# A change to a kernel

A Trainium2 kernel in raw Bass. Each change is traced through the code before it is run; then its result is given, and at the end why.

## The inputs

From the reference program:

~~~python
kernel_name = 'mk_sandwich_d2_jaxref_r8_e1aa6a'
~~~

The reference program's inputs, by name, type and shape:

~~~text
L0_attn_x: float32 [2, 1024, 512]
L0_attn_w_q: float32 [512, 512]
L0_attn_w_k: float32 [512, 512]
L0_attn_w_v: float32 [512, 512]
L0_attn_w_o: float32 [512, 512]
L0_ffn_gate_w: int32 [1376, 512]
L0_ffn_gate_s: float32 [1376, 1]
L0_ffn_up_w: int32 [1376, 512]
L0_ffn_up_s: float32 [1376, 1]
L0_ffn_down_w: int32 [512, 1376]
L0_ffn_down_s: float32 [512, 1]
L1_attn_Wqkv: float32 [512, 544]
L1_attn_Wo: float32 [512, 512]
L1_ffn_W: float32 [512, 512]
L1_ffn_b: float32 [512]
L1_ffn_A: float32 [8, 512, 16]
L1_ffn_B: float32 [8, 16, 512]
L1_ffn_p_scores: float32 [8]
~~~

## The kernel

This version passes the check below. Parts that the changes do not touch are left out, as marked.

~~~python
from contextlib import ExitStack
import numpy as np
import concourse.bass as bass
from concourse import mybir
F32 = mybir.dt.float32
F32R = mybir.dt.float32r
BF16 = mybir.dt.bfloat16
I32 = mybir.dt.int32
ALU = mybir.AluOpType
ACT = mybir.ActivationFunctionType
AX = mybir.AxisListType
P = 128
BATCH, SEQ, D = 2, 1024, 512
TOK = BATCH * SEQ
NT = TOK // P
DC = D // P
BLK = 512
NB = TOK // BLK
TB = BLK // P
HEADS, HD = 32, 16
GH = 4
NG = HEADS // GH
ITS = BATCH * NG
HALF = 512
KT = SEQ // P
QT = HALF // P
SCALE = HD ** -0.5
FF = 1376
FT = -(-FF // P)
# ... lines 30 to 35 stand in the diff
MAIN = HD * len(Q_PARTS)
ALIBI = 9
SHIFT = 3
def widths(causal, half):
    out = []
    for kt in range(KT):
        first = kt * P - half * HALF
        if causal and first >= HALF:
            break
        diagonal = causal and first >= 0
        out.append((first if diagonal else 0, diagonal))
    return out
def settle(engine, passed):
    engine.sem_inc(passed, 1)
# ... lines 50 to 53 left out
class Norm:
    def __init__(self, sb, ps, sems, tag, buffers=2):
# ... lines 56 to 63 left out
        self.tp = ps(f"tp{tag}", [P, 2, DC, P], F32)
# ... lines 65 to 68 left out
    def parts(self, nb, c, cols=slice(0, BLK)):
        b = nb % self.buffers
        return self.high[:, b, c, cols], self.low[:, b, c, cols]
def load_block(sp, n, x, nb, free=None):
# ... lines 73 to 78 left out
def norm_vector(dve, n, nb):
# ... lines 80 to 92 left out
    for i in range(TB):
        dve.tensor_scalar(n.xn[:, i, :], n.x[:, nb % 2, i, :], n.mv[:, i, 0:1], n.rstd[:, i:i + 1],
                          ALU.subtract, ALU.mult).then_inc(n.normed, 1)
# ... lines 96 to 98 left out
def norm_turn(pe, n, ident, nb):
    for i in range(TB):
# ... lines 101 to 104 left out
        for c in range(DC):
            ins = pe.transpose(n.tp[:, i % 2, c, :], n.xn[:, i, c * P:(c + 1) * P], ident[:, :])
        ins.then_inc(n.turned, 1)
# ... lines 108 to 120 left out
class Weights:
    def __init__(self, sb, sems, tag, aps):
# ... lines 123 to 126 left out
        for k, ap in aps.items():
            shape = [P, ap.shape[0] // P, ap.shape[1]]
            self.raw[k] = sb(f"{k}_raw{tag}", shape, F32)
            self.high[k], self.low[k] = (sb(f"{k}_{x}{tag}", shape, F32R) for x in ("high", "low"))
# ... lines 131 to 137 left out
    def split_low(self, dve, keys):
        for k in keys:
            dve.wait_ge(self.high_out, self.order.index(k) + 1)
            dve.tensor_tensor(self.low[k][:, :, :], self.raw[k][:, :, :], self.high[k][:, :, :].bitcast(F32),
                              ALU.subtract).then_inc(self.ready, 1)
    def count(self, k):
        return self.order.index(k) + 1
    def parts(self, k, c, cols):
        return self.high[k][:, c, cols], self.low[k][:, c, cols]
class Residual:
    def __init__(self, sb, sems, tag):
# ... lines 149 to 154 left out
        self.stored = sems("x_stored")
def residual_vector(dve, r, y, t):
# ... lines 157 to 166 left out
    dve.tensor_scalar(r.yn[:, t % 2, :], y, r.mv[:, 0:1], r.rstd[:, :], ALU.subtract,
                      ALU.mult).then_inc(r.normed, 1)
# ... lines 169 to 174 left out
def store_block(sp, r, n, out, nb):
    sp.wait_ge(r.added, TB * (nb + 1))
    if nb:
        sp.wait_ge(r.stored, 16 * nb)
    sp.dma_start(out[BLK * nb:BLK * (nb + 1), :].rearrange("(t p) d -> p t d", p=P), n.x[:, nb % 2, :, :]
                 ).then_inc(r.stored, 16)
def project(nc, sb, ps, sems, tag, x, ident, w_aps, outputs, constants=()):
    n_out = len(outputs)
    splits = [u for u, o in enumerate(outputs) if o[0] == "split"]
    vs = [u for u, o in enumerate(outputs) if o[0] == "v"]
    ns, nv = len(splits), len(vs)
    n = Norm(sb, ps, sems, tag)
    parts = sb(f"parts{tag}", [P, ns, 3, BLK], BF16)
    rest = sb(f"rest{tag}", [P, ns, BLK], F32)
    vout = sb(f"vout{tag}", [P, TB, D if nv == TB else outputs[vs[0]][3]], F32)
    w = Weights(sb, sems, tag, w_aps)
    acc = ps(f"acc_ps{tag}", [P, 6, BLK], F32)
    made = sems("product_made")
# ... lines 193 to 199 stand in the diff
        q, b = (u - 6, nb) if u >= 6 else (n_out + u - 6, nb - 1)
        return (rest_out, b * ns + splits.index(q) + 1) if q in splits else (v_out, b * nv + vs.index(q) + 1)
    with nc.Block() as block:
        @block.sync
        def _(sp):
            for dst, src in constants:
                sp.dma_start(dst, src).then_inc(const_loaded, 16)
            load_block(sp, n, x, 0)
            w.load(sp)
            load_block(sp, n, x, 1)
            def store(nb, first):
                for u, o in enumerate(outputs):
                    if u in splits:
                        s = splits.index(u)
                        sp.wait_ge(low_out, nb * ns + s + 1)
                        src = parts[o[3]:o[3] + o[4], s, :, :]
                    else:
# ... lines 217 to 230 stand in the diff
                for s in which:
                    u = splits[s]
                    o = outputs[u]
                    rows = slice(o[3], o[3] + o[4])
                    dve.wait_ge(hi_out, nb * ns + s + 1)
                    if nb:
                        dve.wait_ge(low_out, (nb - 1) * ns + s + 1)
                    dve.scalar_tensor_tensor(out=rest[rows, s, :], in0=acc[rows, u % 6, :], scalar=o[5],
                                             in1=parts[rows, s, 0, :], op0=ALU.mult, op1=ALU.subtract
# ... lines 240 to 244 left out
            for nb in range(NB):
                if nb < NB - 1:
                    norm_vector(dve, n, nb + 1)
                rests(nb, range(0, 4))
                if nb < NB - 1:
# ... lines 250 to 252 left out
        def _(pool):
            with pool.Fori(0, NB) as nb:
                for s, u in enumerate(splits):
                    o = outputs[u]
                    rows = slice(o[3], o[3] + o[4])
# ... lines 258 to 260 left out
                    settle(pool, passed)
                    pool.tensor_copy(parts[rows, s, 1, :], rest[rows, s, :]).then_inc(mid_out, 1)
                    pool.wait_ge(mid_out, nb * ns + s + 1)
                    pool.tensor_tensor(parts[rows, s, 2, :], rest[rows, s, :], parts[rows, s, 1, :],
                                       ALU.subtract).then_inc(low_out, 1)
                    if o[4] < P:
                        pool.wait_ge(low_out, nb * ns + s + 1)
                        settle(pool, passed)
        @block.scalar
        def _(act):
            def copies(nb, us, first):
                for u in us:
# ... lines 273 to 279 stand in the diff
                                       scale=o[5]).then_inc(hi_out, 1)
                    elif o[4]:
                        act.activation(vout[:, :, :], acc[:, u % 6, 0:TB * o[3]].rearrange(
                            "p (t c) -> p t c", t=TB), ACT.Copy).then_inc(v_out, 1)
                    else:
                        act.activation(vout[:, vs.index(u), :], acc[:, u % 6, :], ACT.Copy).then_inc(v_out, 1)
            norm_root(act, n, 0)
            w.split_high(act, w.order[:1])
            norm_high(act, n, 0)
            w.split_high(act, w.order[1:])
            for nb in range(NB):
                if nb < NB - 1:
                    norm_root(act, n, nb + 1)
                copies(nb, range(0, 4), nb == 0)
                if nb < NB - 1:
                    norm_high(act, n, nb + 1)
                copies(nb, range(4, n_out), nb == 0)
        @block.tensor
        def _(pe):
            def products(nb, us, first):
                for u in us:
                    o = outputs[u]
                    if first:
                        pe.wait_ge(w.ready, w.count(o[1]))
                    old = bank_free(u, nb, first)
                    if old:
                        pe.wait_ge(*old)
                    bank = acc[:, u % 6, :]
                    if u in splits:
                        for c in range(DC):
                            ins = split_product(pe, bank, w.parts(o[1], c, slice(o[2], o[2] + P)), n.parts(nb, c),
                                                c == 0, c == DC - 1)
                    else:
                        for k, t in enumerate(range(TB) if o[4] else [vs.index(u)]):
                            for c in range(DC):
                                ins = split_product(pe, bank[:, k * o[3]:(k + 1) * o[3]],
                                                    n.parts(nb, c, slice(t * P, (t + 1) * P)),
                                                    w.parts(o[1], c, slice(o[2], o[2] + o[3])),
                                                    c == 0, c == DC - 1)
                    ins.then_inc(made, 1)
            if constants:
                pe.wait_ge(const_loaded, 16 * len(constants))
            norm_turn(pe, n, ident, 0)
            for nb in range(NB):
                pe.wait_ge(n.ready, TB * (nb + 1))
                products(nb, range(0, 4), nb == 0)
# ... lines 326 to 332 stand in the diff
    kh = 1 if causal else GH
    qst = sb(f"q_stack{tag}", [rows, 3, 2, GH, HALF], BF16)
    kst = sb(f"k_stack{tag}", [rows, 3, kh, SEQ], BF16)
    vload = sb(f"v_load{tag}", [P, KT, kh, HD], F32)
    vone = sb(f"v_ones{tag}", [P, KT, kh, 2 * HD], F32)
    probs = sb(f"probs{tag}", [P, 16, HALF], F32)
    maxes = sb(f"maxes{tag}", [P, 2, GH * QT], F32)
    mrow = sb(f"mrow{tag}", [GH * QT, P], F32)
    mneg = sb(f"mneg{tag}", [GH * QT, P], F32)
    mrest = sb(f"mrest{tag}", [GH * QT, P], F32)
    mparts = sb(f"mparts{tag}", [GH * QT, 3, P], BF16)
    s_ps = ps(f"s_ps{tag}", [P, 2, SEQ], F32)
    st_ps = ps(f"st_ps{tag}", [P, 3, HALF], F32)
    o_ps = ps(f"o_ps{tag}", [P, HALF], F32)
    stacks, v_in, v_set, fixed = sems("stacks_loaded"), sems("v_loaded"), sems("v_spread"), sems("fixed_rows")
    scored, maxed = sems("row_scores_ready"), sems("row_max_ready")
    st_made, st_used = sems("key_scores_ready"), sems("key_scores_used")
# ... lines 350 to 369 stand in the diff
    def is_last(it, k=1):
        return isinstance(it, int) and it >= ITS - k
    def bank_of(n):
        return n % 3
    skipped = where[("max", 1, 0)]
    def taken(it, n):
        return 1 + n_takes * it + n + 1 - (1 if is_last(it) and n >= skipped else 0)
    def used_before(it, n):
# ... lines 378 to 381 left out
        return taken(it, m)
    def max_take(n):
        group, half = n
        if half == 1:
            return taken(group, where[("max", 0, 0)])
        if isinstance(group, int) and group == 0:
            return 1
        return taken(group - 1, where[("max", 1, 0)])
    ring = 4
    n_loads = 16 * (3 * len(Q_PARTS) + (2 if causal else 0))
    loop = range(1, ITS - 3)
    assert len(loop) % 3 == 0 and n_steps % ring == 0
# ... lines 394 to 398 left out
        for it in range(ITS - 3, ITS):
            body(it, it % 3, True)
    def key_width(half, qt):
        return (half * QT + qt + 1) * P if causal else SEQ
    with nc.Block() as block:
        @block.sync
        def _(sp):
            def load_stacks(it, buf):
                for r, (a, b) in enumerate(zip(Q_PARTS, K_PARTS)):
                    dst = slice(HD * r, HD * r + HD)
                    for half in range(2):
                        sp.dma_start(qst[dst, buf, half, :, :], qparts(a, it, half)).then_inc(stacks, 16)
                    sp.dma_start(kst[dst, buf, :, :], kparts(b, it)).then_inc(stacks, 16)
                if causal:
                    for half in range(2):
                        sp.dma_start(qst[MAIN:top, buf, half, :, :], bias_q(it, half)).then_inc(stacks, 16)
            def load_v(it):
                sp.dma_start(vload[:, :, :, :].rearrange("p k h d -> p k (h d)"), vrows(it)).then_inc(v_in, 16)
            def max_rows(n, half, buf):
                sp.wait_ge(m_parts, n + 1)
                for p in range(SHIFT):
                    sp.dma_start(qst[top + p:top + p + 1, buf, half, :, :].rearrange(
                        "r h (q c) -> r (h q) c", c=P), mparts[:, p, :]).then_inc(m_rows, 16)
            def body(it, buf, before):
                if before:
                    sp.wait_ge(st_made, 1 + n_takes * it)
                if not is_last(it, 2):
                    sp.wait_ge(stacks, n_loads * (it + 2))
                    settle(sp, sp_passed)
                    load_stacks(it + 2, (buf + 2) % 3)
                if not is_last(it):
                    sp.wait_ge(v_set, it + 2)
                    settle(sp, sp_passed)
                    load_v(it + 1)
                max_rows(2 * it + 1, 1, buf)
                if not is_last(it):
                    max_rows(2 * it + 2, 0, (buf + 1) % 3)
            for buf in range(3):
                for h in range(kh):
                    sp.dma_start(kst[MAIN:rows, buf, h, :], fixed_k[ALIBI - bias_rows:, :]).then_inc(fixed, 16)
# ... lines 439 to 446 left out
        def _(pool):
            def spread(it, before):
                pool.wait_ge(v_in, 16 * (it + 1))
                if before:
                    pool.wait_ge(pv_done, n_steps * it)
                    settle(pool, passed)
                pool.tensor_copy(vone[:, :, :, 0:HD], vload[:, :, :, :]).then_inc(v_set, 1)
            def split_max(n, turned, before):
                pool.wait_ge(st_used, max_take(turned))
                settle(pool, passed)
                pool.tensor_scalar(mneg[:, :], mrow[:, :], -1.0, None, ALU.mult).then_inc(m_neg, 1)
                pool.wait_ge(m_neg, n + 1)
                if before:
                    pool.wait_ge(m_rows, 16 * SHIFT * n)
                    settle(pool, passed)
# ... lines 462 to 465 left out
                settle(pool, passed)
# ... lines 467 to 469 left out
            def body(it, before, last):
                spread(it, before)
                split_max(2 * it + 1, (it, 1), True)
                if not last:
# ... lines 474 to 482 left out
        def _(act):
            def body(it, before, last):
                for n, (kind, i, h) in enumerate(takes):
                    if kind == "max" and last and i == 1:
                        continue
                    act.wait_ge(st_made, taken(it, n))
                    if kind == "max":
                        act.wait_ge(m_neg, 2 * it + 1 + i)
                        act.activation(mrow[:, :], st_ps[0:GH * QT, bank_of(n), 0:P],
                                       ACT.Copy).then_inc(st_used, 1)
                        continue
                    first = steps[i][2]
                    if h == 0 and (before or i >= ring):
                        act.wait_ge(pv_done, n_steps * it + i - ring + 1)
                    act.activation(probs[:, (i % ring) * GH + h, first:HALF], st_ps[:, bank_of(n), first:HALF],
                                   ACT.Exp).then_inc(st_used, 1)
            act.wait_ge(st_made, 1)
            act.activation(mrow[:, :], st_ps[0:GH * QT, 2, 0:P], ACT.Copy).then_inc(st_used, 1)
# ... lines 501 to 503 left out
            body(ITS - 1, True, True)
        @block.vector
        def _(dve):
            def maximum(group, n, half, qt, h):
                dve.wait_ge(scored, 2 * GH * QT * group + n + 1)
                dve.reduce_max(maxes[:, half, h * QT + qt:h * QT + qt + 1],
                               s_ps[:, n % 2, 0:key_width(half, qt)], AX.X).then_inc(maxed, 1)
# ... lines 511 to 516 stand in the diff
                        if n == half * GH * QT:
                            dve.wait_ge(st_made, max_take((it, half)))
                        maximum(it + 1, n, half, qt, h)
                    if i == 0 and before:
# ... lines 521 to 526 stand in the diff
            body(0, False, False)
            with dve.Fori(1, ITS - 1) as it:
                body(it, True, False)
            body(ITS - 1, True, True)
            copy_o(ITS - 1, 1)
        @block.tensor
        def _(pe):
            def row_scores(group, buf, n, half, qt, h):
                if not (isinstance(group, int) and group == 0 and n < 2):
                    pe.wait_ge(maxed, 2 * GH * QT * group + n - 1)
                q = qst[0:top, buf, half, h, qt * P:(qt + 1) * P]
# ... lines 538 to 547 stand in the diff
            def turn_max(group, half, bank):
                pe.wait_ge(maxed, 2 * GH * QT * group + (half + 1) * GH * QT)
# ... lines 550 to 562 stand in the diff
                ins.then_inc(pv_done, 1)
            def body(it, buf, before):
# ... lines 565 to 571 stand in the diff
                    spacing = -(-len(units) // 2)
                    for h in range(GH):
                        n = where[("exp", i, h)]
# ... lines 575 to 584 stand in the diff
                                row_scores(it + 1, (buf + 1) % 3, *unit)
                            units = units[spacing:]
                    if i == 0 and before:
# ... lines 588 to 594 stand in the diff
            pe.wait_ge(stacks, n_loads)
            pe.wait_ge(v_set, 1)
            pe.wait_ge(fixed, 16 * 3 * kh)
            for half in range(2):
                for n, (_, qt, h) in enumerate(row_units[half]):
                    row_scores(0, 0, half * GH * QT + n, half, qt, h)
                if half == 0:
                    turn_max(0, 0, 2)
            run(pe, body)
            values(ITS - 1, n_steps - 1)
def output(nc, sb, ps, sems, tag, x, x_out, ident, ot, wo_ap):
# ... lines 606 to 612 left out
    a_ps = ps(f"a_ps{tag}", [P, 2, NG, P], F32)
    b_ps = ps(f"b_ps{tag}", [P, 2, DC, P], F32)
    y_ps = ps(f"y_ps{tag}", [P, 2, D], F32)
    x_loaded, turned, inverted, scaled = sems("x_loaded"), sems("o_turned"), sems("sums_inverted"), sems("o_scaled")
    back, high_out, ready, made = sems("o_turned_back"), sems("ohT_ready"), sems("oT_ready"), sems("y_made")
    with nc.Block() as block:
        @block.sync
        def _(sp):
            w.load(sp)
            for nb in range(NB + 1):
                if nb < NB:
                    if nb:
                        sp.wait_ge(x_loaded, 16 * nb)
                    if nb >= 2:
                        sp.wait_ge(r.stored, 16 * (nb - 1))
                    sp.dma_start(xt[:, nb % 2, :, :], x[BLK * nb:BLK * (nb + 1), :].rearrange(
                        "(t p) d -> p t d", p=P)).then_inc(x_loaded, 16)
                if nb:
                    sp.wait_ge(r.added, TB * nb)
                    if nb > 1:
                        sp.wait_ge(r.stored, 16 * (nb - 1))
                    sp.dma_start(x_out[BLK * (nb - 1):BLK * nb, :].rearrange("(t p) d -> p t d", p=P),
                                 xt[:, (nb - 1) % 2, :, :]).then_inc(r.stored, 16)
            sp.wait_ge(r.stored, 16 * NB)
        @block.tensor
        def _(pe):
            def turn(t):
                if t >= 2:
                    pe.wait_ge(scaled, t - 1)
                for g in range(NG):
                    ins = pe.transpose(a_ps[:, t % 2, g, :], ot(t // (SEQ // P), g, t % (SEQ // P)), ident[:, :])
                ins.then_inc(turned, 1)
            turn(0)
            for t in range(NT):
# ... lines 647 to 649 left out
                for c in range(DC):
                    ins = pe.transpose(b_ps[:, t % 2, c, :], on[:, c * P:(c + 1) * P], ident[:, :])
                ins.then_inc(back, 1)
# ... lines 653 to 659 left out
                for c in range(DC):
                    ins = split_product(pe, y_ps[:, t % 2, :], (onh[:, c, :], onl[:, c, :]),
                                        w.parts("wo", c, slice(0, D)), c == 0, c == DC - 1)
                ins.then_inc(made, 1)
        @block.vector
        def _(dve):
            def scale(t):
                dve.wait_ge(turned, t + 1)
                sums = a_ps[:, t % 2, :, :].rearrange("p g (h c) -> p (g h) c", h=GH)
# ... lines 669 to 672 left out
                dve.tensor_tensor(on[:, :].rearrange("p (h c) -> p h c", c=HD), sums[:, :, 0:HD],
                                  recip[:, :].rearrange("p (h a) -> p h a", a=1).broadcast_to([P, HEADS, HD]),
                                  ALU.mult).then_inc(scaled, 1)
# ... lines 676 to 690 left out
        def _(act):
# ... lines 692 to 701 left out
        def _(pool):
# ... lines 703 to 706 left out
def gated_ffn(nc, sb, ps, sems, tag, x, x_out, ident, gate_w, gate_s, up_w, up_s, down_w, down_s):
    n, r = Norm(sb, ps, sems, tag, buffers=1), Residual(sb, sems, tag)
    HW = FF // 2
    land = sb(f"land{tag}", [P, 2, HW], I32)
    wg, wu = ([sb(f"w{k}_{x_}{tag}", [P, DC, FF], F32R) for x_ in ("high", "low")] for k in "gu")
# ... lines 712 to 719 left out
    g_ps = ps(f"g_ps{tag}", [P, BLK], F32)
    u_ps = ps(f"u_ps{tag}", [P, BLK], F32)
    y_ps = ps(f"y_ps{tag}", [P, TB, D], F32)
# ... lines 723 to 733 left out
    for j, k in enumerate(frows):
        pieces.append((down_w[j * P:j * P + k, :], wd[0][0:k, j, :], wd[1][0:k, j, :]))
    def landing(i):
        src = pieces[i][0]
        return land[0:src.shape[0], i % 2, 0:src.shape[1]]
    def slots(b):
        return range(n_gate_up + 2 * b, min(n_gate_up + 2 * b + 2, len(pieces)))
    with nc.Block() as block:
        @block.sync
        def _(sp):
            load_block(sp, n, x, 0)
            for i in range(len(pieces)):
# ... lines 746 to 748 left out
                if i == 4:
                    for dst, src in ((sg, gate_s), (su, up_s), (ds, down_s)):
                        sp.dma_start(dst[:, :], src).then_inc(s_loaded, 16)
            load_block(sp, n, x, 1)
            for nb in range(NB):
                store_block(sp, r, n, x_out, nb)
                if nb + 2 < NB:
                    load_block(sp, n, x, nb + 2, (r.stored, 16 * (nb + 1)))
            sp.wait_ge(r.stored, 16 * NB)
        @block.gpsimd
        def _(pool):
# ... lines 760 to 762 left out
        def _(act):
# ... lines 764 to 771 left out
            for nb in range(NB):
                for j, k in enumerate(frows):
# ... lines 774 to 784 left out
                if nb < NB - 1:
# ... lines 786 to 790 left out
        def _(dve):
# ... lines 792 to 794 left out
            def scaled(t):
                if t >= 2:
                    dve.wait_ge(r.added, t - 1)
                dve.tensor_tensor(r.yn[:, t % 2, :], y_ps[:, t % TB, :], ds[:, :], ALU.mult).then_inc(y_scaled, 1)
# ... lines 799 to 805 left out
            for nb in range(NB):
                for j, k in enumerate(frows):
# ... lines 808 to 812 left out
                    dve.scalar_tensor_tensor(out=h[0:k, :], in0=u_ps[0:k, :], scalar=su[0:k, j:j + 1],
                                             in1=silu[0:k, :], op0=ALU.mult, op1=ALU.mult).then_inc(h_out, 1)
# ... lines 815 to 819 left out
                if nb < NB - 1:
# ... lines 821 to 826 left out
        def _(pe):
            def down(nb, j):
# ... lines 829 to 834 left out
                for i in range(TB):
                    cols = slice(i * P, (i + 1) * P)
                    ins = split_product(pe, y_ps[:, i, :], (hh[0:k, c % 2, cols], hl[0:k, c % 2, cols]),
                                        (wd[0][0:k, j, :], wd[1][0:k, j, :]), j == 0, j == FT - 1)
                ins.then_inc(y_made, 1)
            norm_turn(pe, n, ident, 0)
            for nb in range(NB):
                pe.wait_ge(n.ready, TB * (nb + 1))
                for j, k in enumerate(frows):
                    c = nb * FT + j
                    for w, bank, old, made in ((wg, g_ps, silu_out, g_made), (wu, u_ps, h_out, u_made)):
# ... lines 846 to 849 left out
                        for d in range(DC):
                            cols = slice(j * P, j * P + k)
                            ins = split_product(pe, bank[0:k, :], (w[0][:, d, cols], w[1][:, d, cols]),
                                                n.parts(nb, d), d == 0, d == DC - 1)
                        ins.then_inc(made, 1)
                    if j:
                        down(nb, j - 1)
                if nb < NB - 1:
                    norm_turn(pe, n, ident, nb + 1)
                down(nb, FT - 1)
def adapter_ffn(nc, sb, ps, sems, tag, x, out, ident, w_ap, b_ap, a_ap, bm_ap, p_ap):
    n, r = Norm(sb, ps, sems, tag), Residual(sb, sems, tag)
# ... lines 862 to 869 left out
    square = sb(f"square{tag}", [P, 2, D], F32)
    norms = sb(f"norms{tag}", [P, 2, 2], F32)
    gamma = sb(f"gamma{tag}", [P, 3], F32)
    u_ps = ps(f"u_ps{tag}", [ER, BLK], F32)
    z_ps = ps(f"z_ps{tag}", [P, 2, D], F32)
    m_ps = ps(f"m_ps{tag}", [P, 2, D], F32)
# ... lines 876 to 879 left out
    with nc.Block() as block:
        @block.sync
        def _(sp):
# ... lines 883 to 887 left out
            for nb in range(NB):
                store_block(sp, r, n, out, nb)
                if nb + 2 < NB:
                    load_block(sp, n, x, nb + 2, (r.stored, 16 * (nb + 1)))
            sp.wait_ge(r.stored, 16 * NB)
        @block.gpsimd
        def _(pool):
# ... lines 895 to 897 left out
        def _(act):
# ... lines 899 to 903 left out
            for nb in range(NB):
                if nb < NB - 1:
# ... lines 906 to 912 left out
                for i in range(TB):
# ... lines 914 to 920 left out
                    act.activation(square[:, 0, :], z[:, par, :], ACT.Square,
                                   accum_out=norms[:, par, 0:1]).then_inc(z_squared, 1)
                    act.wait_ge(m_made, t + 1)
                    act.activation(square[:, 1, :], m_ps[:, par, :], ACT.Square,
# ... lines 925 to 928 left out
                    if i == 1 and nb < NB - 1:
# ... lines 930 to 932 left out
        def _(dve):
# ... lines 934 to 938 left out
            for nb in range(NB):
                if nb < NB - 1:
# ... lines 941 to 946 left out
                for i in range(TB):
# ... lines 948 to 951 left out
                    if i == 1 and nb < NB - 1:
# ... lines 953 to 958 left out
                    dve.scalar_tensor_tensor(out=gamma[:, 2:3], in0=norms[:, par, 0:1], scalar=CLAMP,
                                             in1=gamma[:, 1:2], op0=ALU.mult, op1=ALU.mult).then_inc(g_steps, 1)
# ... lines 961 to 964 left out
                    dve.scalar_tensor_tensor(out=y[:, par, :], in0=m_ps[:, par, :], scalar=gamma[:, 2:3],
                                             in1=z[:, par, :], op0=ALU.mult, op1=ALU.add).then_inc(g_steps, 1)
# ... lines 967 to 969 left out
        def _(pe):
            norm_turn(pe, n, ident, 0)
            for nb in range(NB):
# ... lines 973 to 977 left out
                for c in range(DC):
                    ins = split_product(pe, u_ps[:, :], w.parts("a", c, slice(0, ER)), n.parts(nb, c),
                                        c == 0, c == DC - 1)
                ins.then_inc(u_made, 1)
                if nb == 0:
                    pe.wait_ge(w.ready, w.count("bm"))
                for i in range(TB):
# ... lines 985 to 988 left out
                    for c in range(DC):
                        ins = split_product(pe, z_ps[:, t % 2, :], n.parts(nb, c, cols),
                                            w.parts("w", c, slice(0, D)), c == 0, c == DC - 1)
                    ins.then_inc(z_made, 1)
                    pe.wait_ge(u_out, nb + 1)
                    if t >= 2:
                        pe.wait_ge(g_steps, 5 * (t - 1))
                    split_product(pe, m_ps[:, t % 2, :], (uh[:, nb % 2, cols], ul[:, nb % 2, cols]),
                                  w.parts("bm", 0, slice(0, D)), True, True).then_inc(m_made, 1)
# ... lines 998 to 1010 stand in the diff
        v_rows = [nc.dram_tensor("v_rows0", (ITS, P, KT, GH * HD), F32, kind="Internal").ap(),
                  nc.dram_tensor("v_rows1", (BATCH, P, KT, HD), F32, kind="Internal").ap()]
        def one(i):
            return slice(i, i + 1) if isinstance(i, int) else bass.ds(i, 1)
        def store_parts(scratch, j):
            def to(nb, s):
                b, th = nb // 2, nb % 2
                v = scratch.rearrange("c (b i) e (h t) -> c b (i e) h t", b=BATCH, h=2)
# ... lines 1019 to 1030 left out
        def phase():
            ctx, mine = ExitStack(), []
            phases[0] += 1
            number = phases[0]
            def sb(name, shape, dt):
                return ctx.enter_context(nc.sbuf_tensor(name, shape, dt))
            def ps(name, shape, dt):
                return ctx.enter_context(nc.psum_tensor(name, shape, dt))
            def sems(name):
                mine.append(nc.alloc_semaphore(f"{name}_{number}"))
                return mine[-1]
            def give_back():
                nc.clear_and_free_semaphores(mine)
                nc.all_engine_barrier()
            ctx.callback(give_back)
            return ctx, sb, ps, sems
        out0 = [("split", "q", j * P, 0, P, SCALE, store_parts(q_parts[0], j)) for j in range(DC)]
        out0 += [("split", "k", j * P, 0, P, 1.0, store_parts(k_parts[0], j)) for j in range(DC)]
        out0 += [("v", "v", 0, D, False, store_v0)] * TB
        out0 = out0[:8] + [("v", "v", 0, D, False, store_v0) for _ in range(TB)]
        kv = HEADS * HD + 2 * HD - P
        out1 = [("split", "qkv", j * P, 0, P, SCALE, store_parts(q_parts[1], j)) for j in range(DC)]
# ... lines 1053 to 1059 stand in the diff
                if layer == 0:
                    project(nc, sb, ps, sems, "A", xs[0], ident, {"q": w_q, "k": w_k, "v": w_v}, out0, consts)
                else:
                    project(nc, sb, ps, sems, "F", xs[2], ident, {"qkv": wqkv}, out1)
            if stop <= 4 * layer + 1:
                break
            with ExitStack() as kept:
                tag = "BG"[layer]
                oT = kept.enter_context(nc.sbuf_tensor(f"oT{tag}", [P, ITS, 2, HALF], F32))
                def ot(it, half):
# ... lines 1070 to 1076 left out
                    if layer:
                        return k_parts[1][c, one(it // NG)].rearrange("b d (h t) -> (b d) h t", h=1)
                    v = k_parts[0].rearrange("c i (h d) t -> c i d h t", d=HD)
                    return v[c, one(it)].rearrange("i d h t -> (i d) h t")
                def v_of(it):
                    return v_rows[layer][one(it // NG if layer else it)].rearrange("i p k c -> (i p) k c")
                def bias_q(it, half):
                    return bias_q_in[one(it % NG), :, half].rearrange("i r h t -> (i r) h t")
# ... lines 1085 to 1091 stand in the diff
                with ctx:
                    output(nc, sb, ps, sems, "CH"[layer], xs[2 * layer], xs[2 * layer + 1], ident, o_tile, (w_o, wo1)[layer])
            if stop <= 4 * layer + 2:
                break
            ctx, sb, ps, sems = phase()
            with ctx:
                if layer == 0:
                    gated_ffn(nc, sb, ps, sems, "D", xs[1], xs[2], ident, gate_w, gate_s, up_w, up_s, down_w, down_s)
                else:
                    adapter_ffn(nc, sb, ps, sems, "I", xs[3], xs[4], ident, w1, b1, a1, bm1, p1)
            if stop <= 4 * layer + 3:
                break
        if stop < 99:
            dump = whole.enter_context(nc.semaphore("dump"))
            with nc.Block() as block:
                @block.sync
                def _(sp):
                    sp.dma_start(out, xs[{2: 1, 3: 2, 6: 3}[stop]]).then_inc(dump, 16)
                    sp.wait_ge(dump, 16)
def shape_constants():
    bf = np.dtype("bfloat16")
    def parts(a, n):
        a, out = a.astype(np.float32), []
        for _ in range(n):
            out.append(a.astype(bf))
            a = a - out[-1].astype(np.float32)
        return out
    later = np.arange(P)[None, :] > np.arange(P)[:, None]
    mask_q = np.where(later, np.float32(-1e30), np.float32(0)).astype(bf)
    pos = np.arange(SEQ, dtype=np.float32)
    slopes = (2.0 ** (-0.25 * np.arange(1, HEADS + 1, dtype=np.float64))).astype(np.float32)
    ones = np.ones((HEADS, SEQ), np.float32)
    slope_parts, pos_parts = parts(slopes[:, None] * ones, 3), parts(pos, 2)
    query_parts = parts(-slopes[:, None] * pos[None, :], 3)
    q_rows = np.stack([s for s in slope_parts for _ in pos_parts] + query_parts)
    k_rows = np.stack([p for _ in slope_parts for p in pos_parts] + [np.ones(SEQ, bf)] * (3 + SHIFT))
# ... lines 1128 to 1134 stand in the diff
    from concourse.bass_utils import run_bass_kernel_spmd as _run
    a = {k: np.asarray(v) for k, v in inputs.items()}
    def columns(v):
        return np.pad(v.reshape(FF), (0, FT * P - FF)).reshape(FT, P).T
    arrays = {
        "x": a["L0_attn_x"].reshape(TOK, D),
        "w_q": a["L0_attn_w_q"].T, "w_k": a["L0_attn_w_k"].T, "w_v": a["L0_attn_w_v"].T, "w_o": a["L0_attn_w_o"].T,
        "gate_w": a["L0_ffn_gate_w"].T, "gate_s": columns(a["L0_ffn_gate_s"]), "up_w": a["L0_ffn_up_w"].T,
        "up_s": columns(a["L0_ffn_up_s"]), "down_w": a["L0_ffn_down_w"].T,
        "down_s": np.broadcast_to(a["L0_ffn_down_s"].reshape(1, D), (P, D)),
        "wqkv": a["L1_attn_Wqkv"], "wo1": a["L1_attn_Wo"], "w1": a["L1_ffn_W"].T,
        "b1": np.broadcast_to(a["L1_ffn_b"].reshape(1, D), (P, D)),
        "a1": a["L1_ffn_A"].transpose(1, 0, 2).reshape(D, ER), "bm1": a["L1_ffn_B"].reshape(ER, D),
        "p1": np.repeat(a["L1_ffn_p_scores"], ER // 8).reshape(ER, 1),
# ... lines 1149 to 1152 left out
    for name, v in arrays.items():
        v = np.ascontiguousarray(v)
        in_map[f"in_{name}"] = v
        args.append(nc.dram_tensor(f"in_{name}", v.shape, mybir.dt.from_np(v.dtype), kind="ExternalInput").ap())
    args.append(nc.dram_tensor("out_0", (TOK, D), F32, kind="ExternalOutput").ap())
# ... lines 1158 to 1160 left out
~~~

## The check

Each version is built for the chip and then run in the instruction-level simulator with its race detector on. The run must end, and the outputs must be finite and agree with the reference within bounds. A version can fail by a data race, a semaphore race, a deadlock, NaN or inf, wrong values, a read of memory that it has not written, or a refusal by the build. The simulator fills memory that was never written with NaN and refuses most reads of bytes that still belong to an earlier tile.

## Change 1, to the kernel above

~~~diff
--- before.py
+++ after.py
@@ -30,6 +30,7 @@
 FLAST = FF - (FT - 1) * P
 LN_EPS = 1e-5
 ER = 128
+LARGE = 3e38
 CLAMP, NORM_EPS = 0.5, 1e-6
 Q_PARTS = (0, 0, 0, 1, 1, 2)
 K_PARTS = (0, 1, 2, 0, 1, 0)
@@ -193,7 +194,11 @@
     passed = sems("pool_passed")
     hi_out, rest_out, mid_out, low_out = (sems(k) for k in (
         "part0_ready", "rest_ready", "part1_ready", "parts_ready"))
-    v_out, stored, const_loaded = sems("v_ready"), sems("stored"), sems("constants_loaded")
+    v_out, const_loaded = sems("v_ready"), sems("constants_loaded")
+    stored = [sems(f"stored{i}") for i in range(3)]
+    assert n_out % 3 == 0
+    def stores(u, nb):
+        return stored[u % 3], 16 * (nb * (n_out // 3) + u // 3 + 1)
     def bank_free(u, nb, first):
         if u < 6 and first:
             return None
@@ -217,14 +222,15 @@
                         s = vs.index(u)
                         sp.wait_ge(v_out, nb * nv + s + 1)
                         src = vout[:, :, :] if o[4] else vout[:, s, :].rearrange("p (g c) -> p g c", g=NG)
-                    if not (first and u == 0):
-                        sp.wait_ge(stored, 16 * (nb * n_out + u))
-                    sp.dma_start(o[-1](nb, s), src).then_inc(stored, 16)
+                    if not (first and u < 3):
+                        sp.wait_ge(*(stores(u - 3, nb) if u >= 3 else stores(n_out + u - 3, nb - 1)))
+                    sp.dma_start(o[-1](nb, s), src).then_inc(stored[u % 3], 16)
             for nb in range(NB):
                 if nb + 2 < NB:
                     load_block(sp, n, x, nb + 2, (n.normed, TB * (nb + 1)))
                 store(nb, nb == 0)
-            sp.wait_ge(stored, 16 * NB * n_out)
+            for u in range(n_out - 3, n_out):
+                sp.wait_ge(*stores(u, NB - 1))
         @block.vector
         def _(dve):
             def rests(nb, which):
@@ -273,7 +279,7 @@
                     o = outputs[u]
                     act.wait_ge(made, nb * n_out + u + 1)
                     if not first:
-                        act.wait_ge(stored, 16 * ((nb - 1) * n_out + u + 1))
+                        act.wait_ge(*stores(u, nb - 1))
                     if u in splits:
                         rows = slice(o[3], o[3] + o[4])
                         act.activation(parts[rows, splits.index(u), 0, :], acc[rows, u % 6, :], ACT.Copy,
@@ -326,7 +332,7 @@
                 if nb < NB - 1:
                     norm_turn(pe, n, ident, nb + 1)
                 products(nb, range(4, n_out), nb == 0)
-def attention(nc, sb, ps, sems, tag, causal, qparts, kparts, vrows, ot, ident, ident_bf, mask_q, mask_k, fixed_k, bias_q):
+def attention(nc, sb, ps, sems, tag, causal, qparts, kparts, vrows, ot, ident, ident_bf, mask_q, keep, fixed_k, bias_q):
     bias_rows = ALIBI if causal else 0
     top = MAIN + bias_rows
     rows = top + SHIFT
@@ -350,20 +356,24 @@
     m_neg, m_part0, m_rest, m_part1, m_parts, m_rows = (sems(n) for n in (
         "max_negated", "max_part0", "max_rest", "max_part1", "max_parts_ready", "max_rows_ready"))
     pv_done, o_out = sems("probs_used"), sems("o_copied")
-    passed, sp_passed = sems("pool_passed"), sems("sp_passed")
+    passed, sp_passed, masked = sems("pool_passed"), sems("sp_passed"), sems("probs_masked")
     steps = [(half, kt, *w) for half in range(2) for kt, w in enumerate(widths(causal, half))]
     n_steps = len(steps)
+    diagonals = [i for i, s in enumerate(steps) if s[3]]
+    n_diagonal = len(diagonals)
     first_of = [next(i for i, s in enumerate(steps) if s[0] == half) for half in range(2)]
     row_units = [[(half, qt, h) for qt in range(QT) for h in range(GH)] for half in range(2)]
     units_at = [[] for _ in steps]
     for half in range(2):
         mine = [i for i, s in enumerate(steps) if s[0] == half]
+        mine = mine[:-1] if causal and half else mine
         for n, unit in enumerate(row_units[half]):
             units_at[mine[n * len(mine) // len(row_units[half])]].append((half * GH * QT + n, *unit))
+    turn_at = [f + (0 if causal else 1) for f in first_of]
     takes = []
     for i, s in enumerate(steps):
         takes += [("exp", i, h) for h in range(GH)]
-        if i == first_of[s[0]] + 1:
+        if i == turn_at[s[0]]:
             takes.append(("max", s[0], 0))
     where = {t: n for n, t in enumerate(takes)}
     n_takes = len(takes)
@@ -511,6 +521,13 @@
             def copy_o(it, half):
                 dve.wait_ge(pv_done, n_steps * it + (first_of[1] if half == 0 else n_steps))
                 dve.tensor_copy(ot(it, half), o_ps[:, :]).then_inc(o_out, 1)
+            def mask(it, i):
+                first = steps[i][2]
+                dve.wait_ge(st_used, taken(it, where[("exp", i, GH - 1)]))
+                square = probs[:, (i % ring) * GH:(i % ring + 1) * GH, first:first + P]
+                dve.scalar_tensor_tensor(
+                    out=square, in0=square, scalar=LARGE, op0=ALU.min, op1=ALU.mult,
+                    in1=keep[:, :].rearrange("p (h q) -> p h q", h=1).broadcast_to([P, GH, P])).then_inc(masked, 1)
             def body(it, before, last):
                 for i in range(n_steps):
                     for n, half, qt, h in units_at[i] if not last else ():
@@ -521,6 +538,8 @@
                         copy_o(it - 1, 1)
                     if i == first_of[1]:
                         copy_o(it, 0)
+                    if steps[i][3]:
+                        mask(it, i)
             for half in range(2):
                 for n, (_, qt, h) in enumerate(row_units[half]):
                     maximum(0, half * GH * QT + n, half, qt, h)
@@ -538,10 +557,10 @@
                 width = key_width(half, qt)
                 for a in range(0, width, HALF):
                     b = min(a + HALF, width)
-                    masked = causal and b == width
+                    diagonal = causal and b == width
                     ins = pe.matmul(s_ps[:, n % 2, a:b], q, kst[0:top, buf, h % kh, a:b],
-                                    start=True, stop=not masked)
-                    if masked:
+                                    start=True, stop=not diagonal)
+                    if diagonal:
                         ins = pe.matmul(s_ps[:, n % 2, width - P:width], ident_bf[:, :], mask_q[:, :],
                                         start=False, stop=True)
                 ins.then_inc(scored, 1)
@@ -550,13 +569,16 @@
                 pe.matmul(st_ps[0:GH * QT, bank, 0:P], maxes[:, half, :], ident[:, :],
                           start=True, stop=True).then_inc(st_made, 1)
             def values(it, i):
-                half, kt, first, _ = steps[i]
+                half, kt, first, diagonal = steps[i]
                 if i == 0:
                     pe.wait_ge(v_set, it + 2)
                 if kt == 0 and not (isinstance(it, int) and it == 0 and half == 0):
                     pe.wait_ge(o_out, 2 * it + half)
                 last = i == n_steps - 1 or steps[i + 1][0] != half
-                pe.wait_ge(st_used, taken(it, where[("exp", i, GH - 1)]))
+                if diagonal:
+                    pe.wait_ge(masked, n_diagonal * it + diagonals.index(i) + 1)
+                else:
+                    pe.wait_ge(st_used, taken(it, where[("exp", i, GH - 1)]))
                 for h in range(GH):
                     ins = pe.matmul(o_ps[32 * h:32 * h + 32, first:HALF], vone[:, kt, h % kh, :],
                                     probs[:, (i % ring) * GH + h, first:HALF], start=kt == 0, stop=last)
@@ -565,7 +587,7 @@
                 last = is_last(it)
                 if not last:
                     pe.wait_ge(stacks, n_loads * (it + 2))
-                for i, (half, kt, first, diagonal) in enumerate(steps):
+                for i, (half, kt, first, _) in enumerate(steps):
                     if i == first_of[half]:
                         pe.wait_ge(m_rows, 16 * SHIFT * (2 * it + half + 1))
                     units = [] if last else list(units_at[i])
@@ -575,10 +597,7 @@
                         pe.wait_ge(st_used, used_before(it, n))
                         bank = st_ps[:, bank_of(n), :]
                         ins = pe.matmul(bank[:, first:HALF], kst[0:rows, buf, h % kh, kt * P:(kt + 1) * P],
-                                        qst[0:rows, buf, half, h, first:HALF], start=True, stop=not diagonal)
-                        if diagonal:
-                            ins = pe.matmul(bank[:, first:first + P], ident_bf[:, :], mask_k[:, :],
-                                            start=False, stop=True)
+                                        qst[0:rows, buf, half, h, first:HALF], start=True, stop=True)
                         ins.then_inc(st_made, 1)
                         if h % 2:
                             for unit in units[:spacing]:
@@ -588,7 +607,7 @@
                         values(it - 1, n_steps - 1)
                     if i > 0:
                         values(it, i - 1)
-                    if i == first_of[half] + 1 and not (last and half == 1):
+                    if i == turn_at[half] and not (last and half == 1):
                         n = where[("max", half, 0)]
                         pe.wait_ge(st_used, used_before(it, n))
                         turn_max(it + half, 1 - half, bank_of(n))
@@ -998,13 +1017,13 @@
                     if i == 1 and nb < NB - 1:
                         norm_turn(pe, n, ident, nb + 1)
 def build(nc, x, w_q, w_k, w_v, w_o, gate_w, gate_s, up_w, up_s, down_w, down_s, wqkv, wo1, w1, b1, a1, bm1,
-          p1, ident_in, ident_bf_in, mask_q_in, mask_k_in, fixed_k, bias_q_in, out, stop=99):
+          p1, ident_in, ident_bf_in, mask_q_in, keep_in, fixed_k, bias_q_in, out, stop=99):
     with ExitStack() as whole:
         xs = [x] + [nc.dram_tensor(f"x{k}", (TOK, D), F32, kind="Internal").ap() for k in range(1, 4)] + [out]
         ident = whole.enter_context(nc.sbuf_tensor("ident", [P, P], F32))
         ident_bf = whole.enter_context(nc.sbuf_tensor("ident_bf", [P, P], BF16))
         mask_q = whole.enter_context(nc.sbuf_tensor("mask_q", [P, P], BF16))
-        mask_k = whole.enter_context(nc.sbuf_tensor("mask_k", [P, P], BF16))
+        keep = whole.enter_context(nc.sbuf_tensor("keep", [P, P], F32))
         q_parts = [nc.dram_tensor(f"q_parts{l}", (3, ITS, GH * HD, SEQ), BF16, kind="Internal").ap() for l in range(2)]
         k_parts = [nc.dram_tensor("k_parts0", (3, ITS, GH * HD, SEQ), BF16, kind="Internal").ap(),
                    nc.dram_tensor("k_parts1", (3, BATCH, HD, SEQ), BF16, kind="Internal").ap()]
@@ -1053,7 +1072,7 @@
         out1 += [("split", "qkv", kv, P - 2 * HD, HD, 1.0, store_k1),
                  ("v", "qkv", HEADS * HD + HD, HD, True, store_v1)]
         consts = [(ident[:, :], ident_in), (ident_bf[:, :], ident_bf_in), (mask_q[:, :], mask_q_in),
-                  (mask_k[:, :], mask_k_in)]
+                  (keep[:, :], keep_in)]
         for layer in range(2):
             ctx, sb, ps, sems = phase()
             with ctx:
@@ -1085,7 +1104,7 @@
                 ctx, sb, ps, sems = phase()
                 with ctx:
                     attention(nc, sb, ps, sems, tag, layer == 1, heads_q, heads_k, v_of, ot, ident, ident_bf,
-                              mask_q, mask_k, fixed_k, bias_q)
+                              mask_q, keep, fixed_k, bias_q)
                 ctx, sb, ps, sems = phase()
                 def o_tile(b, g, q):
                     return oT[:, b * NG + g, q // QT, (q % QT) * P:(q % QT + 1) * P]
@@ -1128,7 +1147,7 @@
     bias_q = q_rows.reshape(ALIBI, NG, GH, 2, HALF).transpose(1, 0, 3, 2, 4)
     return {
         "ident": np.eye(P, dtype=np.float32), "ident_bf": np.eye(P).astype(bf), "mask_q": mask_q,
-        "mask_k": np.ascontiguousarray(mask_q.T), "fixed_k": k_rows, "bias_q": np.ascontiguousarray(bias_q),
+        "keep": np.ascontiguousarray(~later.T).astype(np.float32), "fixed_k": k_rows, "bias_q": np.ascontiguousarray(bias_q),
     }
 def kernel(**inputs):
     import concourse.bacc as _bacc
~~~

### Trace

1. The diff in order:
 - `LARGE = 3e38` is new.
 - `stored` in `project` becomes three semaphores, with `stores(u, nb)`. The store chain, final wait and ScalarE's reuse wait change to match.
 - `attention` takes `keep`, adds the semaphore `masked`, and adds `diagonals` and `n_diagonal`.
 - `units_at` leaves out the last causal step of half 1. `turn_at` moves the causal "max" take one step earlier.
 - VectorE gets `mask(it, i)` on `probs`. In `row_scores`, the local `masked` becomes `diagonal`.
 - `values` waits on `masked` for diagonal steps. The `mask_k` matmul goes.
 - `build`, the constants and the input dictionary swap `mask_k` (BF16) for `keep` (F32).

2. `stored`. Layer 0 has n_out = 12 (4 q, 4 k, 4 v) and layer 1 has 6; both divide by 3. In layer 0, store u=0 of nb=1 waits for stores(9, 0) = `stored[0]` at 16*(0+3+1) = 64, the sum of u=0,3,6,9. Store u=3 of nb=1 waits for stores(0, 1) = 16*5 = 80. The last waits are u=9,10,11 at 16*16 = 256 each. At nb=0 with u<3 nothing is pending on that semaphore. Each semaphore therefore has one DMA in flight, so the Trainium skill's hazard in "DMA: Bandwidth & Descriptors", two in-flight DMAs filling one another's count, does not arise.

3. Is `parts` or `vout` overwritten too early, now that stores overlap? ScalarE waits for `stores(u, nb - 1)`, exactly that unit's previous store. VectorE's `rest` waits for `hi_out`, and GpSimd writes slots 1 and 2 from `rest`. GpSimd's lines 258 to 260 are left out, but its inputs come after `hi_out`. The reuse wait covers all three slots.

4. Causal tables. Half 0 has steps 0..3, all diagonal, first = 0,128,256,384. Half 1 has 4..7 full and 8..11 diagonal. So `diagonals` = [0,1,2,3,8,9,10,11], n_diagonal = 8, first_of = [0,4] and turn_at = [0,4]. Takes: exp(0) at 0..3, max 0 at 4, exp(1) at 5..8, exp(4) at 17..20, max 1 at 21, exp(11) ending at 49. n_takes stays 50. Non-causal gives turn_at = [1,9], as before.

5. Banks. Max 0 uses bank 1 and max 1 uses bank 0. ScalarE reads `bank_of(n)` and TensorE passes `bank_of(n)`. The body of `used_before` is left out in part; it ends in `taken(it, m)`. In the last trip take 21 is skipped: if m=21 for n=24, `taken` gives 1+50*it+22-1, the value of take 20, after take 18 on that bank. That is safe and reachable.

6. Can the earlier turn deadlock? At i=0, `turn_max(it, 1, ...)` waits for maxed 32*it+32. Group it's half-1 units were spread over steps 4..10 of trip it-1. For instance n=0,1,2 fall at step 4 and n=3,4 at step 5. VectorE finishes them before mask(it-1, 11). TensorE issues values(it-1, 11) before the turn, waiting for `masked` 8*(it-1)+8, from VectorE's last action in trip it-1. At it=0 the opening row scores and maxima give 32.

7. At i=4, `turn_max(it + 1, 0, ...)` needs maxed 32*(it+1)+16: units at steps 0..3. VectorE at step 3 does units 12..15, then mask(it, 3), which waits for exp(3, 3). TensorE's values(it, 3) waits for masked 8*it+4. VectorE at step 4 takes n=16, first waiting for `st_made` at take 4, already made at i=0. It then takes 17, 18 and `copy_o(it, 0)`, which needs pv_done 12*it+4, issued by TensorE after its step-4 scores. No cycle appears.

8. A middle trip, step 1: `row_scores` for unit 6 needs maxed up to unit 4, behind copy_o(it-1, 1) and mask(it, 0) on VectorE. The first needs values(it-1, 11), issued at i=0; the second needs exp(0, 3), whose ScalarE wait is pv_done 12*it-3. Both are satisfied. Take 7 reuses bank 1 after take 4, whose ScalarE copy waits for m_neg 2*it+1, from trip it-1's split. GpSimd's `spread(it)` needs pv_done 12*it, also issued by then. Step 4 needs m_rows 48*(2*it+2), fed by split 2*it+1, which needs take 4. This closes too.

9. WAR on `maxes`: n=0 of trip it waits for take 21 of it-1, and n=16 waits for take 4 of it. Both are the turns that read those columns.

10. Data order on `probs`: ScalarE exp increments `st_used`; `mask` waits for taken(it, exp(i, 3)); TensorE waits for `masked`; ScalarE's next write to the ring slot waits for pv_done i-3. VectorE's in-place access is therefore enclosed. In the last trip `taken` subtracts one from n>=21 for every user. Final count is 8*16 = 128, matching `values(ITS - 1, 11)`.

11. Operand: `square` is [P,4,128] F32 SBUF, `keep` is broadcast to [P,4,P], both starting in partition 0. The form resembles the `recip` broadcast. GpSimd may contend for the port, which costs only time. `keep` is loaded by SP, TensorE waits for all four constants, and the phase barrier puts attention's VectorE after that.

12. Values. `later[p, f]` is f>p, so `~later.T` at [k, q] is k<=q: right orientation, in F32. Dictionary order and `args` order agree. Unmasked, a later key has positive ALiBi: slope 0.84 times 127 is about 107 above a row max that leaves later keys out, so exp exceeds fp32 and gives inf. Does inf*0 give NaN? `op0=ALU.min` with 3e38 runs first, and 3e38*0 = 0. TensorE reads only finite values. Whether the check objects to an inf in `probs` before that clamp is not printed; its stated demand is finite outputs.

13. Space: `keep` adds 256 bytes per partition. Names: `mask_k` has no printed use left, and `masked` is no longer shadowed.

14. No ordering fault was found. The riskiest new access is VectorE's in-place rewrite of `probs`, closed by `pe.wait_ge(masked, n_diagonal * it + diagonals.index(i) + 1)` and the `pv_done` wait. The remaining risk is the transient inf, neutralised by the `min`. The forecast is a pass.

Verdict before the run: it passes the check (chance of passing: 80 in 100).

### Result

The version produced NaN or inf.

~~~text
NonfiniteError: dt.float32@st_psG_set:[[1536, 128], [1, 512]]_acted has 252 nonfinite elements, 0.384521484375%
~~~

## Trying a fix

Step 12 found it: the check tests the `ACT.Exp` result from `st_psG` before `ALU.min`. 252 of 65536 elements overflow, near the 253 with `0.84 * (k - q)` above 88.7. The exponent must drop before Exp; a constant in the causal `mneg` cancels in the division by the sums.

~~~diff
--- before.py
+++ after.py
@@ -32,4 +32,5 @@
 ER = 128
 LARGE = 3e38
+HEADROOM = 40.0
 CLAMP, NORM_EPS = 0.5, 1e-6
 Q_PARTS = (0, 0, 0, 1, 1, 2)
@@ -465,5 +466,6 @@
                 pool.wait_ge(st_used, max_take(turned))
                 settle(pool, passed)
-                pool.tensor_scalar(mneg[:, :], mrow[:, :], -1.0, None, ALU.mult).then_inc(m_neg, 1)
+                pool.tensor_scalar(mneg[:, :], mrow[:, :], -1.0, -HEADROOM if causal else 0.0, ALU.mult,
+                                   ALU.add).then_inc(m_neg, 1)
                 pool.wait_ge(m_neg, n + 1)
                 if before:
~~~

The worst later key falls from about 107 to about 67, below 88.7, and `keep` then zeroes a finite value. Permitted keys peak at exp(-40), well inside fp32, and their sums scale alike. The left-out reciprocal lines likely add no epsilon; one would spoil the ratio. Rounding of scores near -40 adds a few 1e-6. No semaphore or allocation changes, but a later fault may have been hidden, so a pass is likely, not certain. Chance of passing: 82 in 100.

The patched version passed the check.

The pass confirms that lowering every causal exponent by 40 removes the non-finite activation result, a cure rather than a quieter check; it was not run on a chip. The late mask, the earlier turn and the three store semaphores stay. The `min` with `LARGE` is no longer needed for these inputs. Given up is low-end exponent range, and the margin of about 22 depends on the content terms. That no epsilon enters the left-out reciprocal lines remains a guess.

## Why change 1 failed

Under this check an exponential must have an argument below its overflow limit when it runs; arithmetic on its result comes too late. A very negative argument is harmless, since it gives 0. The rule that decides here is the check's "NaN or inf", which the run shows is applied to the activation result itself. Before the change, `ident_bf` times `mask_k` added -1e30 in PSUM ahead of `ACT.Exp` and drove those elements to 0.

On a chip the printed arithmetic of the failing version is inf, then min 3e38, then times 0 = 0 before TensorE reads. Only the checker likely objects; this was not run on a chip.

The trace in hindsight. Step 12 reached the cause and then closed it wrongly. It wrote that an objection to an inf in `probs` "is not printed; its stated demand is finite outputs". The check's failure list names "NaN or inf" apart from the demand that the outputs be finite, and does not limit it to outputs, so an intermediate inf could not be waved through. Step 14 repeated the mistake by calling the transient inf "neutralised by the `min`".

The clamp sits in `mask`, behind `dve.wait_ge(st_used, ...)`, and `st_used` is incremented by the very activation that writes the inf. The order alone shows that the clamp cannot prevent it. The constant `LARGE = 3e38` itself suggests that very large or infinite values were expected there.

The recounts hold: takes at 4 and 21, `n_takes` 50, eight diagonals, units spread over steps 4 to 10, store values 64, 80 and 256, and 256 added bytes. The patched version keeps the three `stored` semaphores, the earlier `turn_at` and the waits on `masked`, and its pass supports steps 2 to 10.

To carry over. When a causal mask moves from before an exponential to after it, bound the unmasked exponent at its largest bias; if it exceeds about 88.7 in fp32, the activation already writes inf and this check fails there, whatever clamp follows.
